# A change to a kernel

A Trainium2 kernel in raw Bass. Each change is traced through the code before it is run; then its result is given, and at the end why.

## The inputs

From the reference program:

~~~python
kernel_name = 'mk_prb_d2_jaxref_r8_741ee9'
~~~

The reference program's inputs, by name, type and shape:

~~~text
L0_attn_x: float32 [4, 1024, 128]
L0_attn_wq: float32 [128, 128]
L0_attn_bq: float32 [128]
L0_attn_wk: float32 [128, 128]
L0_attn_bk: float32 [128]
L0_attn_wv: float32 [128, 128]
L0_attn_bv: float32 [128]
L0_attn_wo: float32 [128, 128]
L0_attn_bo: float32 [128]
L0_ffn_router_w: float32 [7, 128]
L0_ffn_routing_bias: float32 [7]
L0_ffn_sw1: float32 [352, 128]
L0_ffn_sw2: float32 [128, 352]
L0_ffn_sw3: float32 [352, 128]
L0_ffn_ew1: float32 [7, 352, 128]
L0_ffn_ew2: float32 [7, 128, 352]
L0_ffn_ew3: float32 [7, 352, 128]
L1_attn_w_in: float32 [384, 128]
L1_attn_b_in: float32 [384]
L1_attn_w_out: float32 [128, 128]
L1_attn_b_out: float32 [128]
L1_ffn_theta: float32 [128, 128]
L1_ffn_phi: float32 [128, 128]
L1_ffn_theta_noise: float32 [128, 128]
L1_ffn_phi_noise: float32 [128, 128]
~~~

## The kernel

This version passes the check below. Parts that the changes do not touch are left out, as marked.

~~~python
from contextlib import ExitStack
import concourse.bass as bass
import numpy as np
from concourse import mybir
F32 = mybir.dt.float32
BF16 = mybir.dt.bfloat16
I32 = mybir.dt.int32
U32 = mybir.dt.uint32
ALU = mybir.AluOpType
ACT = mybir.ActivationFunctionType
AX = mybir.AxisListType.X
P = 128
B, N, D = 4, 1024, 128
H = 16
HD = D // H
NT = N // P
HEADS = B * H
GROUP = 4
GROUPS = HEADS // GROUP
PER_BATCH = H // GROUP
E, I = 7, 352
# ... lines 22 to 29 left out
SIDES = [slice(0, 64), slice(64, 128)]
# ... lines 31 to 58 left out
TWO_PI = [6.28125, 0.0019350051879882812, 3.0199159819e-07]
MAGIC = 12582912.0
HALVES = [slice(0, 512), slice(512, 1024)]
def bcast(ap, axis, n):
    return ap.unsqueeze(axis).to_broadcast([*ap.shape[:axis], n, *ap.shape[axis:]])
class Chain:
    def __init__(self, eng, sem, base=0):
        self.eng, self.sem, self.count = eng, sem, base
    def step(self, instruction):
        instruction.then_inc(self.sem, 1)
        self.count += 1
    def wait(self):
        self.eng.wait_ge(self.sem, self.count)
class Order:
    def __init__(self, full, free, tiles):
        self.full, self.free, self.tiles = full, free, tiles
        self.made, self.turn, self.slot, self.of = 0, [0] * len(free), 0, {}
    def again(self):
        new = Order(self.full, self.free, self.tiles)
        new.made, new.turn, new.slot, new.of = self.made, list(self.turn), self.slot, dict(self.of)
        return new
    def begin(self, pe, key, slot=None):
# ... lines 81 to 84 left out
        self.of[key] = (self.made, slot, self.turn[slot])
        self.made, self.turn[slot] = self.made + 1, self.turn[slot] + 1
        return self.tiles[slot]
    def filled(self, eng, key):
        made, slot, _ = self.of[key]
        eng.wait_ge(self.full, made + 1)
        return self.tiles[slot]
    def release(self, key):
        return self.free[self.of[key][1]]
    def emptied(self, eng, key):
        _, slot, turn = self.of[key]
        eng.wait_ge(self.free[slot], turn + 1)
    def all_free(self, eng):
        for slot, turn in enumerate(self.turn):
            if turn:
                eng.wait_ge(self.free[slot], turn)
def build(nc, d):
    with ExitStack() as ctx, ExitStack() as scores_ctx, ExitStack() as room:
        left = lambda n, s, t=F32: ctx.enter_context(nc.sbuf_tensor(n, s, t))
        right = lambda n, s, t=F32: room.enter_context(nc.sbuf_tensor(n, s, t, side="right"))
        sem = lambda n: nc.alloc_semaphore(name=n)
# ... lines 106 to 118 left out
        flag, within, counted_in = left("flag", [1, 1], I32), left("within", [P, 4]), left("counted_in", [1, 1])
        columns = left("columns", [P, 6])
        ones_col, power, bq0s, mcol, top, neg = (columns[:, i:i + 1] for i in range(6))
# ... lines 122 to 127 left out
        zeros = attg[:, :, :].rearrange("p t w -> p (t w)")
        scores = lambda n, s, t=F32: scores_ctx.enter_context(nc.sbuf_tensor(n, s, t))
        S = [scores(f"scores{i}", [P, CH * N]) for i in range(GROUP - 1)]
        with ExitStack() as own:
            setup = lambda n, s, t=F32: own.enter_context(nc.sbuf_tensor(n, s, t))
            ang, noise, turns = (setup(n, [P, 2, D]) for n in ("ang", "noise", "turns"))
# ... lines 134 to 139 left out
        with ExitStack() as own:
            late_room = lambda n, s, t=F32: own.enter_context(nc.sbuf_tensor(n, s, t))
            EX = [late_room(f"exp{i}", [P, 2, N]) for i in range(NT // 2)]
            X = [None] + [late_room(f"X{b}", [P, NT, D]) for b in range(1, B)]
# ... lines 144 to 146 left out
        early = packed("early", right)
        x0 = [right(f"x0_{i}", [P, NT, D]) for i in range(2)]
        xt0, qf0, kf0 = right("xt0", [P, N]), right("qf0", [P, N]), right("kf0", [P, N])
        qp0, kp0 = right("qp0", [P, 3, N], BF16), right("kp0", [P, 3, N], BF16)
        sq, sk = right("sq", [P, N]), right("sk", [P, N])
        sums, sump = right("sums", [64, N]), right("sump", [64, 3, N], BF16)
# ... lines 153 to 173 left out
        psum = lambda c, n, s: c.enter_context(nc.psum_tensor(n, s, F32))
        ring = [psum(ctx, f"ring{i}", [P, N]) for i in range(RING)]
        with ExitStack() as own:
            pvb = [psum(own, f"pvb{i}", [P, 512]) for i in range(2)]
        with ExitStack() as own:
            aux = psum(own, "aux", [P, N])
        angles_in, early_in, fixed_in, limit_in, rows_in, cs_stored = (
            sem(n) for n in ("angles_in", "early_in", "fixed_in", "limit_in", "rows_in", "cs_stored"))
        reduced, trig_done, filled_const, ones_made, ones_stored, places_clear, zeroed, scaled = (
            sem(n) for n in ("reduced", "trig_done", "filled_const", "ones_made", "ones_stored", "places_clear",
                             "zeroed", "scaled"))
        dve_steps, held, flag_ready = sem("dve_steps"), sem("held"), sem("flag_ready")
        pool_steps = sem("pool_steps")
        ring_full = sem("ring_full")
        ring_free = [sem(f"ring_free{i}") for i in range(RING + 1)]
        x_in, x_half = [sem(f"x_in{i}") for i in range(2)], sem("x_half")
        xg_stored = [sem(f"xg_stored{i}") for i in range(2)]
# ... lines 191 to 199 stand in the diff
        val_in = [sem(f"val_in{i}") for i in range(GROUP)]
        root_done, exp_done, pv_done, ot_ready, turned, rden_ready, att_ready, att_out = (
            sem(n) for n in ("root_done", "exp_done", "pv_done", "ot_ready", "turned", "rden_ready", "att_ready",
                             "att_out"))
        router_in, clipped, odds_ready, chosen, routed, tok_in, placed = (
            sem("r_" + n) for n in ("router_in", "clipped", "odds_ready", "chosen", "routed", "tok_in", "placed"))
        w_in, w_rest, xj_in, h1_done, gate_done, tanh_done, part_done, hid_done, y_out, y_stored = (
            sem("j_" + n) for n in ("w_in", "w_rest", "xj_in", "h1_done", "gate_done", "tanh_done", "part_done",
                                    "hid_done", "y_out", "y_stored"))
        late_in, X_in, at_in, ysh_in, yro_in = (sem("b_" + n) for n in ("late_in", "X_in", "at_in", "ysh_in", "yro_in"))
        based, att_added, shared_added, routed_added, var1, std1, xn1_ready, biased = (
            sem("b_" + n) for n in ("based", "att_added", "shared_added", "routed_added", "var", "std", "xn", "biased"))
        q_split1, k_split1, q_stored1, k_stored1, v1_out, mixed, mag_half = (
            sem("b_" + n) for n in ("q_split", "k_split", "q_stored", "k_stored", "v", "mixed", "mag_half"))
        zeroed1, exp1_done, summed, inv_done, w_done, weighed = (
            sem("a1_" + n) for n in ("zeroed", "exp", "summed", "inv", "w", "weighed"))
        stk1_in = [sem(f"stk1_in{i}") for i in range(GROUP)]
        mag_root, mag_added, f_added, out_done = (sem("f_" + n) for n in ("mag_root", "mag_added", "added", "out"))
        g_in, g_s, g_copied, g_root, g_max, g_exp, g_turn, g_pt, g_pv, g_rd, g_att, g_out, g_slot = (
            sem("g_" + n) for n in ("in", "s", "copied", "root", "max", "exp", "turn", "pt", "pv", "rd", "att",
                                    "out", "slot"))
        g1_in, g1_s, g1_max, g1_neg, g1_exp, g1_free = (
            sem("g1_" + n) for n in ("in", "s", "max", "neg", "exp", "free"))
        Q, K = 0, 1
        first_order = Order(ring_full, ring_free, [*(r[:] for r in ring), aux[:]])
# ... lines 225 to 230 left out
        def load_first_tokens(sp):
            for i, done in enumerate((x_in[0], x_half)):
                sp.dma_start(x0[0][:, 4 * i:4 * i + 4, :], rows_of("x", i * 4 * P, 4 * P)).then_inc(done, 16)
# ... lines 234 to 236 left out
        def store_stack(sp, layer, side, parts, b, done, lo=0, hi=P):
            dst = d[f"stack{layer}"][b * D + lo:b * D + hi]
            for part in range(3):
                n, r = 3 - part, PAIRS.index((0, part))
                src = bcast(parts[lo:hi, part, :], 1, n) if side == Q else parts[lo:hi, 0:n, :]
                sp.dma_start(dst[:, r:r + n, side, :], src).then_inc(done, 16)
        def store_sums(sp, b, done, lo=0, hi=H):
            sum_rows = d["sums0"][b * H + lo:b * H + hi]
            sp.dma_start(sum_rows[:, 0:3, 0, :], sump[lo:hi, :, :]).then_inc(done, 16)
            sp.dma_start(sum_rows[:, 3:6, 1, :], sump[32 + lo:32 + hi, :, :]).then_inc(done, 16)
        def store_prepared(sp, o, b):
            lo = GROUP if b == 0 else 0
            sp.wait_ge(q_split, b + 1)
            store_stack(sp, 0, Q, qp0, b, q_stored, lo * HD)
            o.emptied(sp, ("v0", b))
# ... lines 252 to 254 left out
            store_stack(sp, 0, K, kp0, b, k_stored, lo * HD)
        def store_prepared_sums(sp, b):
            sp.wait_ge(sump_ready, b + 1)
            store_sums(sp, b, sum_stored, GROUP if b == 0 else 0)
        def wait_prepared(sp, b):
            sp.wait_ge(q_stored, 48 * (b + 1))
            sp.wait_ge(k_stored, 48 * (b + 1))
            sp.wait_ge(sum_stored, 32 * (b + 1))
            sp.wait_ge(v_stored, 16 * (b + 1))
        def pe_turn0(pe, o, b):
            tile = o.begin(pe, ("turn0", b))
# ... lines 266 to 271 stand in the diff
            o.emptied(pe, ("turn0", b))
            for cols in HALVES:
                mm = nc.tensor.matmul(tile[:, cols], early["w" + name + "0"], xt0[:, cols], start=True, stop=True)
            mm.then_inc(ring_full, 1)
        def pe_value0(pe, o, b):
            tile = o.begin(pe, ("v0", b))
            for t in range(NT):
                mm = nc.tensor.matmul(tile[:, t * P:(t + 1) * P], xt0[:, t * P:(t + 1) * P], early["wv0"],
                                      start=True, stop=True)
            mm.then_inc(ring_full, 1)
        def pe_route0(pe, o, b):
            tile = o.begin(pe, ("route0", b))
            for t in range(NT):
                mm = nc.tensor.matmul(tile[:, t * 8:t * 8 + E], xt0[:, t * P:(t + 1) * P], early["rw"],
                                      start=True, stop=True)
            mm.then_inc(ring_full, 1)
        def pe_sums0(pe, o, b):
# ... lines 289 to 301 stand in the diff
                if b:
                    dve.wait_ge(xn_ready, NT * b)
            if t == 4 and b == 0:
                dve.wait_ge(x_half, 16)
            st = nc.vector.bn_stats(stats[:, t, :], x0[b % 2][:, t, :])
# ... lines 307 to 315 left out
        def pool_deviation(pool, n, ready, done):
            pool.wait_ge(ready, n + 1)
            nc.gpsimd.tensor_tensor(rstd[:], mv[:, :, 1], power.to_broadcast([P, NT]), ALU.pow).then_inc(done, 1)
        def normalise0(eng, which, b):
            eng.wait_ge(std_ready, b + 1)
            for t in range(NT):
                which.tensor_scalar(x0[b % 2][:, t, :], x0[b % 2][:, t, :], mv[:, t, 0:1], rstd[:, t:t + 1],
                                    ALU.subtract, ALU.mult).then_inc(xn_ready, 1)
        def dve_keep_turned0(dve, o, b):
            tile = o.filled(dve, ("turn0", b))
            nc.vector.tensor_copy(xt0[:], tile).then_inc(o.release(("turn0", b)), 1)
# ... lines 327 to 333 stand in the diff
            nc.vector.tensor_scalar(kf0[:], tile, early["bk0"], None, ALU.add).then_inc(o.release(("k0", b)), 1)
        def dve_keep_v0(dve, o, b):
            tile = o.filled(dve, ("v0", b))
            dve.wait_ge(v_stored, 16 * b) if b else dve.wait_ge(filled_const, 3)
            for t in range(NT):
                va = nc.vector.tensor_tensor(vt[:, :, t, 0:HD], tile[:, t * P:(t + 1) * P].rearrange("p (h e) -> p h e", e=HD),
                                             early["bv0"].rearrange("p (h e) -> p h e", e=HD), ALU.add)
            va.then_inc(o.release(("v0", b)), 1)
        def dve_keep_route0(dve, o, b):
            tile = o.filled(dve, ("route0", b))
            nc.vector.tensor_tensor(LG[:, b * NT:(b + 1) * NT, :], tile[:, 0:64].rearrange("p (t e) -> p t e", e=8)[:, :, 0:E],
                                    bcast(fixed["rb"], 1, NT), ALU.add).then_inc(o.release(("route0", b)), 1)
        def dve_keep_sums0(dve, o, b):
            tile = o.filled(dve, ("sums0", b))
            dve.wait_ge(sump_ready, b)
            nc.vector.tensor_copy(sums[:], tile[0:64, :]).then_inc(o.release(("sums0", b)), 1)
        def pool_split0(pool, chain, f, parts, done):
            chain.step(nc.gpsimd.tensor_copy(parts[:, 0, :], f))
            chain.wait()
            chain.step(nc.gpsimd.tensor_tensor(f, f, parts[:, 0, :], ALU.subtract))
            chain.wait()
# ... lines 355 to 368 stand in the diff
            nc.gpsimd.tensor_tensor(sq[:], qf0[:], qf0[:], ALU.mult)
            o.emptied(pool, ("k0", b))
            nc.gpsimd.tensor_tensor(sk[:], kf0[:], kf0[:], ALU.mult).then_inc(sq_ready, 1)
            pool.wait_ge(q_stored, 48 * b)
            pool_split0(pool, chain, qf0[:], qp0, q_split)
            pool.wait_ge(k_stored, 48 * b)
            pool_split0(pool, chain, kf0[:], kp0, k_split)
        def pool_sums0(pool, o, chain, b):
            o.emptied(pool, ("sums0", b))
            pool.wait_ge(sum_stored, 32 * b)
            pool_split0(pool, chain, sums[:], sump, sump_ready)
# ... lines 380 to 430 stand in the diff
            slot = place % 2
            if j == 0:
                pe.wait_ge(stk_in[slot], 64 * (2 * group + place // 2 + 1))
            tile = o.begin(pe, ("qk", group, place, j))
            for side, cols in zip(SIDES, HALVES):
                mm = nc.tensor.matmul(tile[:, cols], stk0[slot][side, K, j * P:(j + 1) * P], stk0[slot][side, Q, cols],
                                      start=True, stop=True)
            mm.then_inc(ring_full, 1)
        def pe_values0(pe, group, place, j):
            if j == 0:
# ... lines 441 to 445 left out
                else:
                    pe.wait_ge(filled_const, 2)
                pe.wait_ge(exp_done, GROUP * group + place + 1)
            for c in range(4):
                mm = nc.tensor.matmul(pvb[place % 2][32 * c:32 * c + VW, 0:256], val[place][:, j, :],
# ... lines 451 to 453 left out
        def pe_turn_out0(pe, group, place):
            pe.wait_ge(ot_ready, GROUP * group + place + 1)
            for t in range(2):
                mm = nc.tensor.transpose(pvb[place % 2][:, 256 + t * P:256 + (t + 1) * P],
                                         ot[:, t * P:(t + 1) * P], ident)
            mm.then_inc(turned, 1)
        def dve_keep_distances(dve, o, group, place, j):
# ... lines 461 to 463 left out
            elif place == GROUP - 1 and j == 0:
                dve.wait_ge(cs_stored, 16)
                dve.wait_ge(ones_stored, 32)
            nc.vector.tensor_scalar(S[place][:, j * N:(j + 1) * N], tile, 1e-12, None,
                                    ALU.max).then_inc(o.release(("qk", group, place, j)), 1)
        def dve_take_out(dve, group, place):
            dve.wait_ge(pv_done, CHG * group + (place + 1) * CH)
            nc.vector.tensor_copy(ot[:], pvb[place % 2][:, 0:256]).then_inc(ot_ready, 1)
        def dve_divide(dve, group, place):
# ... lines 473 to 476 left out
            nc.vector.reciprocal(rden[:, place, :], t[:, :, HD]).then_inc(rden_ready, 1)
            dve.wait_ge(rden_ready, GROUP * group + place + 1)
            nc.vector.tensor_tensor(attg[:, :, place * HD:(place + 1) * HD], t[:, :, 0:HD],
                                    bcast(rden[:, place, :], 2, HD), ALU.mult).then_inc(att_ready, 1)
# ... lines 481 to 494 left out
        def act_exp0(act, group, place):
            act.wait_ge(root_done, GROUP * group + place + 1)
            nc.scalar.activation(S[place][:], S[place][:], ACT.Exp, scale=-1.0).then_inc(exp_done, 1)
        def clear_places(sp):
            sp.wait_ge(filled_const, 1)
# ... lines 500 to 521 left out
        def act_odds(act):
            act.wait_ge(clipped, 1)
            nc.scalar.activation(pr, LG[:, :, :], ACT.Exp, scale=-1.0).then_inc(odds_ready, 1)
        def pe_rank(pe, o):
# ... lines 526 to 530 left out
            nc.tensor.matmul(tile[:, 512:512 + TOK * E], all_ones, one_hot, start=True, stop=True).then_inc(ring_full, 1)
# ... lines 532 to 573 left out
        def dve_keep_ranks(dve, o):
# ... lines 575 to 578 left out
            nc.vector.tensor_copy(run[0], counts).then_inc(o.release(("rank", 0)), 1)
# ... lines 580 to 666 left out
        def pe_tokens(pe, o, v):
# ... lines 668 to 671 left out
            mm.then_inc(ring_full, 1)
        def pe_up(pe, o, v, e):
# ... lines 674 to 678 left out
            for j in range(JOBS):
# ... lines 680 to 684 left out
                mm.then_inc(ring_full, 1)
        def pe_hidden(pe, o, v, i):
# ... lines 687 to 692 left out
            mm.then_inc(ring_full, 1)
        def pe_down(pe, o, v, e):
# ... lines 695 to 702 left out
            mm.then_inc(ring_full, 1)
        def dve_keep_tokens(dve, o, v):
            tile = o.filled(dve, ("tokens", v))
            nc.vector.tensor_copy(xjt[:], tile[:, 0:JOBS * P]).then_inc(o.release(("tokens", v)), 1)
        def dve_keep_up(dve, o, v):
            for j in range(JOBS):
# ... lines 709 to 711 left out
                nc.vector.tensor_tensor(gate[:, j, :], h1[:, j, :], tile[:, 512:512 + I],
                                        ALU.mult).then_inc(o.release(("up", v, j)), 1)
        def act_tanh(act, o, v):
            o.emptied(act, ("up", v, JOBS - 1))
            nc.scalar.activation(h1, h1, ACT.Tanh, scale=0.5).then_inc(tanh_done, 1)
        def pool_hidden(pool, v):
            n = v - FIRST_JOBS + 1
            pool.wait_ge(tanh_done, n)
            nc.gpsimd.tensor_tensor(h1, h1, gate[:, :, :], ALU.mult).then_inc(part_done, 1)
            pool.wait_ge(part_done, n)
            nc.gpsimd.tensor_tensor(gate[:, :, :], gate[:, :, :], h1, ALU.add).then_inc(hid_done, 1)
        def dve_keep_hidden(dve, o, v, i):
            tile = o.filled(dve, ("hidden", v, i))
            pair = slice(2 * i, min(2 * i + 2, JOBS))
            nc.vector.tensor_copy(ht[:, pair, :], tile.rearrange("p (j w) -> p j w", w=512)[:, 0:pair.stop - pair.start, 0:3 * P]
                                  ).then_inc(o.release(("hidden", v, i)), 1)
        def dve_keep_down(dve, o, v):
            tile = o.filled(dve, ("down", v))
            dve.wait_ge(y_stored, 16 * (v - FIRST_JOBS))
            nc.vector.tensor_copy(yj[:, :, :], tile[:, 0:JOBS * P].rearrange("p (j c) -> p j c", c=D)
                                  ).then_inc(o.release(("down", v)), 1)
# ... lines 733 to 855 left out
        def dve_split_k1(dve, o, chain, b, i):
# ... lines 857 to 866 left out
            if i == 3:
                nc.vector.tensor_tensor(kp1[:, 2, :], kf1, kp1[:, 1, :], ALU.subtract).then_inc(k_split1, 1)
        def pe_value1(pe, o, b, slot):
# ... lines 870 to 875 left out
            mm.then_inc(ring_full, 1)
            yield
        def dve_keep_v1(dve, o, b):
            tile = o.filled(dve, ("v1", b))
            nc.vector.tensor_tensor(V1[b][:, :, :], tile.rearrange("p (t c) -> p t c", c=D),
                                    bcast(late["bv1"], 1, NT), ALU.add).then_inc(o.release(("v1", b)), 1)
        def pe_mix(pe, o, b, i, slot):
# ... lines 883 to 888 left out
            mm.then_inc(ring_full, 1)
            yield
        def dve_square_mix(dve, o, b, i):
            tile = o.filled(dve, ("mix", b, i))
            dve.wait_ge(mag_half, 2 * b + i)
            parts = tile.rearrange("p (t a c) -> p t a c", a=2, c=D)
            nc.vector.tensor_copy(ri, parts).then_inc(o.release(("mix", b, i)), 1)
# ... lines 896 to 910 left out
        def load_stack1(sp, n, done):
            sp.dma_start(stk1[n % GROUP][0:SUM_ROW], d["stack1"][n * HD:(n + 1) * HD].rearrange("e r s t -> (e r) s t")
                         ).then_inc(done, 16)
# ... lines 914 to 918 left out
        def pe_scores1(pe, o, n, i):
# ... lines 920 to 922 left out
            scores1(tile, n % GROUP, i).then_inc(ring_full, 1)
        def act_exp1(act, o, n, i):
# ... lines 925 to 930 left out
            if sum_by_act(n, i):
                if n >= 2 * GROUP:
                    act.wait_ge(w_done, n // GROUP - 1)
                nc.scalar.activation(EX[i // 2][:, i % 2, :], tile, ACT.Exp, scale=SCALE1,
                                     accum_out=den[n // GROUP % 2][:, n % GROUP, i:i + 1]
                                     ).then_inc(o.release(("qk1", n, i)), 1)
            else:
                nc.scalar.activation(EX[i // 2][:, i % 2, :], tile, ACT.Exp, scale=SCALE1
                                     ).then_inc(o.release(("qk1", n, i)), 1)
# ... lines 940 to 947 left out
        def dve_weigh(dve, u, sums_ready, count):
            side, b = u % 2, u // PER_BATCH
            dve.wait_ge(sums_ready, count)
            nc.vector.reciprocal(wsum[side][:], den[side][:]).then_inc(inv_done, 1)
            dve.wait_ge(inv_done, u + 1)
            nc.vector.tensor_tensor(wsum[side][:], wsum[side][:], den[side][:], ALU.mult).then_inc(w_done, 1)
# ... lines 954 to 959 left out
        def pe_turn_end(pe, o, b, slot):
# ... lines 961 to 966 left out
            mm.then_inc(ring_full, 1)
            yield
        def dve_keep_end(dve, o, b):
            tile = o.filled(dve, ("fturn", b))
            nc.vector.tensor_copy(fatt[:], tile).then_inc(o.release(("fturn", b)), 1)
        def pe_project_end(pe, o, b, slot):
# ... lines 973 to 979 left out
            mm.then_inc(ring_full, 1)
            yield
        def dve_add_end(dve, o, b):
            tile = o.filled(dve, ("fwo", b))
            dve.wait_ge(biased, b + 1)
            nc.vector.tensor_tensor(X[b][:, :, :], X[b][:, :, :], tile.rearrange("p (t c) -> p t c", c=D),
                                    ALU.add).then_inc(o.release(("fwo", b)), 1)
        def pe_turn_last(pe, o, half, slot):
# ... lines 988 to 992 left out
            mm.then_inc(ring_full, 1)
        def dve_keep_last(dve, o, half):
            tile = o.filled(dve, ("fturn", B - 1, half))
            nc.vector.tensor_copy(fatt[:, HALVES[half]], tile[:, 0:512]).then_inc(o.release(("fturn", B - 1, half)), 1)
        def pe_project_last(pe, o, half):
# ... lines 998 to 1002 left out
            mm.then_inc(ring_full, 1)
        def dve_add_last(dve, o, half):
            tile = o.filled(dve, ("fwo", B - 1, half))
            tokens_of = X[B - 1][:, 4 * half:4 * half + 4, :]
            nc.vector.tensor_tensor(tokens_of, tokens_of, tile[:, 0:512].rearrange("p (t c) -> p t c", c=D), ALU.add
                                    ).then_inc(o.release(("fwo", B - 1, half)), 1)
# ... lines 1009 to 1026 left out
        def general0(eng, which):
# ... lines 1028 to 1031 left out
            with eng.Fori(0, GROUPS) as u:
                with eng.Fori(0, GROUP) as h:
                    n = u * GROUP + h
                    if which == "sp":
                        eng.wait_ge(g_att, NT * n + 1)
                        eng.wait_ge(zeroed, 2)
# ... lines 1038 to 1043 left out
                    if which == "pool":
                        eng.wait_ge(g_att, NT * (n + 1) + 1)
                        eng.dma_start(d["att0"][bass.ds(u, 1), :, bass.ds(h * HD, HD)]
                                      .rearrange("o (t p) w -> p (o t) w", p=P),
                                      attg[:, :, 0:HD]).then_inc(g_out, 16)
                        eng.wait_ge(g_out, 16 * (n + 1))
                        eng.sem_inc(g_slot, 1)
                    for i in range(NT) if which in ("pe", "act", "dve") else ():
# ... lines 1052 to 1070 left out
                        if which == "dve":
# ... lines 1072 to 1075 left out
                            nc.vector.tensor_reduce(mcol, S[0][:, 0:N], axis=AX, op=ALU.min).then_inc(g_max, 1)
# ... lines 1077 to 1079 left out
                            nc.vector.reciprocal(rden[:, 0, 0:1], pvb[0][:, HD:VW]).then_inc(g_rd, 1)
# ... lines 1081 to 1083 left out
                            nc.vector.tensor_scalar(attg[:, i, 0:HD], pvb[0][:, 0:HD], rden[:, 0, 0:1], None,
                                                    ALU.mult).then_inc(g_att, 1)
                        if which == "act":
# ... lines 1087 to 1089 left out
                            nc.scalar.activation(S[0][:, 0:N], S[0][:, 0:N], ACT.Exp, bias=mcol,
                                                 scale=-1.0).then_inc(g_exp, 1)
        def general1(eng, which, u):
            for h in range(GROUP):
# ... lines 1094 to 1099 left out
                for i in range(NT):
# ... lines 1101 to 1107 left out
                    if which == "dve":
                        eng.wait_ge(g1_s, k + 1)
                        nc.vector.tensor_reduce(top, ring[0][:], axis=AX, op=ALU.max).then_inc(g1_max, 1)
                        eng.wait_ge(g1_max, k + 1)
                        nc.vector.tensor_scalar(neg, top, -SCALE1, None, ALU.mult).then_inc(g1_neg, 1)
# ... lines 1113 to 1149 left out
        def count_turns(pool, steps):
            pool.wait_ge(angles_in, 64)
            steps.step(nc.gpsimd.tensor_tensor(ang[:, :, :], ang[:, :, :], noise[:, :, :], ALU.add))
            steps.wait()
            for i, quarter in ((0, 0.25), (1, 0.0)):
                steps.step(nc.gpsimd.tensor_scalar(turns[:, i, :], ang[:, i, :],
                                                   float(1 / (2 * np.pi)), quarter, ALU.mult, ALU.add))
            steps.wait()
# ... lines 1158 to 1170 stand in the diff
                                    ).then_inc(reduced, 1)
        orders = []
        block = ctx.enter_context(nc.Block())
# ... lines 1174 to 1194 stand in the diff
            def general(pe):
                o = general_order
                for b in range(1, B):
                    pe_turn0(pe, o, b)
                    for name in "qk":
                        pe_project0(pe, o, b, name)
# ... lines 1201 to 1226 left out
            def fast(pe):
# ... lines 1228 to 1276 left out
                for b in range(B):
                    for s in range(H * NT):
# ... lines 1279 to 1291 left out
                        if b + 1 < B:
# ... lines 1293 to 1318 left out
                            for i, start in enumerate(MIX_AT):
# ... lines 1320 to 1332 left out
        def _(sp):
            load_first_tokens(sp)
            sp.dma_start(fixed["full"][:], d["fixed_full"]).then_inc(fixed_in, 16)
            load_tokens(sp, first_order, 1)
            sp.wait_ge(ones_made, 1)
            for side, row in ((0, 0), (1, 3)):
                sp.dma_start(d["sums0"][:, row:row + 3, 1 - side, :],
# ... lines 1340 to 1352 stand in the diff
                clear_places(sp)
                for b in range(1, B):
                    if b > 1:
                        load_tokens(sp, o, b)
                    store_tokens(sp, b)
# ... lines 1358 to 1360 left out
                sp.wait_ge(ones_stored, 32)
# ... lines 1362 to 1387 left out
                sp.wait_ge(out_done, 16 * B)
            def fast(sp):
                o = fast_order
                def stack(n):
                    if n == GROUP or n % H == 0 and n:
# ... lines 1393 to 1403 stand in the diff
                    for place in range(GROUP):
                        o.filled(sp, ("qk", r, place, CH - 1))
                        n = r * GROUP + place
                        if n + 2 < HEADS:
                            stack(n + 2)
# ... lines 1409 to 1453 left out
                for n in range(HEADS):
# ... lines 1455 to 1464 left out
                    o.filled(sp, ("qk1", n, NT - 1))
# ... lines 1466 to 1472 left out
                for half in range(2):
                    o.emptied(sp, ("fwo", B - 1, half))
# ... lines 1475 to 1477 left out
        @block.scalar
        def _(act):
            act.dma_start(early["full"][:], d["early_full"]).then_inc(early_in, 16)
            act.dma_start(limit["full"][:], d["limit_full"]).then_inc(limit_in, 16)
            for i, (a, b) in enumerate((("theta", "theta_noise"), ("phi", "phi_noise"))):
# ... lines 1483 to 1490 stand in the diff
                                     ).then_inc(trig_done, 1)
            def general(act):
                sines(act)
                general0(act, "act")
                act_odds(act)
                for v in range(FIRST_JOBS, LAST_JOBS + 1):
                    act_tanh(act, general_order, v)
                act_magnitudes(act)
                for u in range(GROUPS):
# ... lines 1500 to 1510 stand in the diff
                        act_root(act, o, r, place) if r else act_first_root(act, o, place)
                    for place in range(GROUP):
                        if place == 2:
                            if r == FIRST_JOBS - 1:
# ... lines 1515 to 1525 left out
        def _(pool):
            rows = early["rows"]
# ... lines 1528 to 1531 left out
            nc.gpsimd.memset(ones_rows[:], 1.0).then_inc(ones_made, 1)
            for i in range(2):
                nc.gpsimd.memset(stk0[i][:].rearrange("r s t -> r (s t)").bitcast(F32), 0.0).then_inc(zeroed, 1)
            pool.wait_ge(pool_steps, 1)
# ... lines 1536 to 1541 stand in the diff
            def store_sines(pool):
                pool.wait_ge(trig_done, 1)
                pool.dma_start(d["cs"], cs0[:]).then_inc(cs_stored, 16)
            def general(pool):
                o, chain = general_order, Chain(pool, pool_steps, 1)
# ... lines 1547 to 1615 left out
        def _(dve):
            chain = Chain(dve, dve_steps)
            nc.vector.memset(ones_col, 1.0)
            nc.vector.memset(expert[:], 0)
            nc.vector.memset(zeros, 0.0).then_inc(filled_const, 1)
            for i in range(2):
                nc.vector.memset(pvb[i][:], 0.0)
            nc.vector.memset(vt[:].rearrange("p h t w -> p (h t) w")[:, :, HD], 1.0).then_inc(filled_const, 2)
            def measure0(chain, b):
                for t in range(NT):
                    dve_stats0(dve, chain, b, t)
                dve_variance(dve, chain, var_ready)
            dve.wait_ge(early_in, 16)
            dve.wait_ge(limit_in, 16)
            for i, biases in enumerate((early["full"][:, -2:], limit["full"][:, -2:])):
# ... lines 1631 to 1642 stand in the diff
            nc.vector.tensor_copy(masked[:], tile[:, 0:4 * P]).then_inc(first_order.release(("gram", 0)), 1)
            first_order.emptied(dve, ("gram", 0))
            chain.step(nc.vector.scalar_tensor_tensor(out=masked[:], in0=masked[:], scalar=-1.0, in1=masked[:],
                                                      op0=ALU.mult, op1=ALU.max))
            chain.wait()
            for i in range(4):
                piece = masked[:, i * P:(i + 1) * P]
                g = nc.vector.scalar_tensor_tensor(out=piece, in0=piece, scalar=1.0, in1=limit["heads"],
                                                   op0=ALU.mult, op1=ALU.mult, accum_out=row_sums[:, i:i + 1])
            chain.step(g)
            chain.wait()
            chain.step(nc.vector.tensor_tensor(row_sums[:], row_sums[:], bias_part[:], ALU.add))
            chain.wait()
            for layer in range(2):
                cols = slice(2 * layer, 2 * layer + 2)
# ... lines 1658 to 1665 stand in the diff
            chain.wait()
            nc.vector.tensor_copy(flag[:], counted_in[:]).then_inc(flag_ready, 1)
            dve_first(dve, first_order, chain)
            done = chain.count
            def finish_first(chain):
                dve.wait_ge(rows_in, 32)
                dve_keep_v0(dve, first_order, 0)
                dve_keep_route0(dve, first_order, 0)
# ... lines 1674 to 1699 left out
            def general(dve):
# ... lines 1701 to 1708 left out
                dve.wait_ge(ones_stored, 32)
# ... lines 1710 to 1830 left out
def kernel(L0_attn_x, L0_attn_wq, L0_attn_bq, L0_attn_wk, L0_attn_bk, L0_attn_wv, L0_attn_bv,
# ... lines 1832 to 1879 left out
    for layer in "01":
        d["stack" + layer] = nc.dram_tensor("stack" + layer, (HEADS * HD, len(PAIRS), 2, N), BF16,
                                            kind="Internal").ap()
    d["sums0"] = nc.dram_tensor("sum_rows0", (HEADS, 6, 2, N), BF16, kind="Internal").ap()
# ... lines 1884 to 1892 left out
~~~

## The check

Each version is built for the chip and then run in the instruction-level simulator with its race detector on. The run must end, and the outputs must be finite and agree with the reference within bounds. A version can fail by a data race, a semaphore race, a deadlock, NaN or inf, wrong values, a read of memory that it has not written, or a refusal by the build. The simulator fills memory that was never written with NaN and refuses most reads of bytes that still belong to an earlier tile.

## Change 1, to the kernel above

~~~diff
--- before.py
+++ after.py
@@ -191,9 +191,11 @@
         var_ready, std_ready, xn_ready = (sem(n) for n in ("var_ready", "std_ready", "xn_ready"))
         sq_ready, q_split, k_split, sump_ready = (
             sem(n) for n in ("sq_ready", "q_split", "k_split", "sump_ready"))
-        root_first, q_ready, k_ready, sk_ready, qr_ready, q_half, first_stored, ang_steps = (
-            sem(n) for n in ("root_first", "q_ready", "k_ready", "sk_ready", "qr_ready", "q_half", "first_stored",
-                             "ang_steps"))
+        root_first, gram_half, turn_half, q_heads, q_rest, k_heads, squares, sum_heads = (
+            sem(n) for n in ("root_first", "gram_half", "turn_half", "q_heads", "q_rest", "k_heads", "squares",
+                             "sum_heads"))
+        q_half, k_half, sum_half = (sem(n) for n in ("q_half", "k_half", "sum_half"))
+        first_q, first_k, first_sums, ang_steps = (sem(n) for n in ("first_q", "first_k", "first_sums", "ang_steps"))
         q_stored, k_stored, sum_stored, v_stored = (
             sem(n) for n in ("q_stored", "k_stored", "sum_stored", "v_stored"))
         stk_in = [sem(f"stk_in{i}") for i in range(2)]
@@ -266,6 +268,8 @@
             for t in range(NT):
                 pe.wait_ge(xn_ready, NT * b + t + 1)
                 mm = nc.tensor.transpose(tile[:, t * P:(t + 1) * P], x0[b % 2][:, t, :], ident)
+                if b == 0 and t == 3:
+                    mm.then_inc(turn_half, 1)
             mm.then_inc(ring_full, 1)
         def pe_project0(pe, o, b, name):
             tile = o.begin(pe, (name + "0", b))
@@ -289,13 +293,18 @@
             tile = o.begin(pe, ("sums0", b))
             if b:
                 pe.wait_ge(sq_ready, b)
-            else:
-                o.emptied(pe, ("q0", 0))
-                pe.wait_ge(sk_ready, 1)
-            for cols in HALVES:
+            for i, cols in enumerate(HALVES[::-1]):
+                if b == 0:
+                    pe.wait_ge(squares, i + 1)
                 nc.tensor.matmul(tile[0:32, cols], early["blk"][:, 0:32], sq[:, cols], start=True, stop=True)
+            for i, cols in enumerate(HALVES):
+                if b == 0:
+                    pe.wait_ge(squares, i + 3)
                 mm = nc.tensor.matmul(tile[32:64, cols], early["blk"][:, 32:64], sk[:, cols], start=True, stop=True)
             mm.then_inc(ring_full, 1)
+        def pe_busy(n):
+            for _ in range(n):
+                nc.tensor.matmul(pvb[0][:, 0:256], zeros[:, 0:P], zeros, start=True, stop=True)
         def dve_stats0(dve, chain, b, t):
             if t == 0:
                 dve.wait_ge(x_in[b % 2], 16 * (b // 2 + 1))
@@ -327,7 +336,7 @@
         def dve_keep_q0(dve, o, b):
             tile = o.filled(dve, ("q0", b))
             dve.wait_ge(q_split, b)
-            nc.vector.tensor_scalar(qf0[:], tile, -2.0, bq0s, ALU.mult, ALU.add).then_inc(o.release(("q0", b)), 1)
+            nc.vector.tensor_scalar(qf0[:], tile, bq0s, None, ALU.add).then_inc(o.release(("q0", b)), 1)
         def dve_keep_k0(dve, o, b):
             tile = o.filled(dve, ("k0", b))
             dve.wait_ge(k_split, b)
@@ -355,14 +364,6 @@
             chain.step(nc.gpsimd.tensor_copy(parts[:, 1, :], f))
             chain.wait()
             nc.gpsimd.tensor_tensor(parts[:, 2, :], f, parts[:, 1, :], ALU.subtract).then_inc(done, 1)
-        def dve_split(dve, chain, f, parts, done):
-            chain.step(nc.vector.tensor_copy(parts[:, 0, :], f))
-            chain.wait()
-            chain.step(nc.vector.tensor_tensor(f, f, parts[:, 0, :], ALU.subtract))
-            chain.wait()
-            chain.step(nc.vector.tensor_copy(parts[:, 1, :], f))
-            chain.wait()
-            nc.vector.tensor_tensor(parts[:, 2, :], f, parts[:, 1, :], ALU.subtract).then_inc(done, 1)
         def pool_qk0(pool, o, chain, b):
             o.emptied(pool, ("sums0", b - 1))
             o.emptied(pool, ("q0", b))
@@ -380,51 +381,87 @@
         def act_first(act, o):
             act.wait_ge(var_ready, 1)
             nc.scalar.activation(rstd[:], mv[:, :, 1], ACT.Sqrt).then_inc(root_first, 1)
-            tile = o.filled(act, ("turn0", 0))
-            for cols in HALVES:
-                cp = nc.scalar.activation(xt0[:, cols], tile[:, cols], ACT.Copy)
-            cp.then_inc(o.release(("turn0", 0)), 1)
+            act.wait_ge(turn_half, 1)
+            tile = o.tiles[o.of[("turn0", 0)][1]]
+            nc.scalar.activation(xt0[:, HALVES[0]], tile[:, HALVES[0]], ACT.Copy)
+            o.filled(act, ("turn0", 0))
+            nc.scalar.activation(xt0[:, HALVES[1]], tile[:, HALVES[1]], ACT.Copy
+                                 ).then_inc(o.release(("turn0", 0)), 1)
             act.wait_ge(scaled, 1)
             tile = o.filled(act, ("q0", 0))
-            nc.scalar.activation(qf0[:], tile, ACT.Identity, bias=bq0s, scale=-2.0)
-            nc.scalar.activation(qp0[:, 0, :], tile, ACT.Identity, bias=bq0s, scale=-2.0).then_inc(q_ready, 1)
-            nc.scalar.activation(sq[:], tile, ACT.Square, bias=bq0s, scale=-2.0).then_inc(o.release(("q0", 0)), 1)
-            act.wait_ge(k_ready, 1)
-            nc.scalar.activation(sk[:], kf0[:], ACT.Square).then_inc(sk_ready, 1)
-            act.wait_ge(qr_ready, 1)
+            for cols in HALVES:
+                nc.scalar.activation(qp0[:, 0, cols], tile[:, cols], ACT.Identity, bias=bq0s).then_inc(q_heads, 1)
+            nc.scalar.activation(sq[:, HALVES[1]], tile[:, HALVES[1]], ACT.Square, bias=bq0s).then_inc(squares, 1)
+            act.wait_ge(q_rest, 1)
+            nc.scalar.activation(sq[:, HALVES[0]], tile[:, HALVES[0]], ACT.Square, bias=bq0s).then_inc(squares, 1)
+            tile = o.filled(act, ("k0", 0))
+            nc.scalar.activation(sk[:, HALVES[0]], tile[:, HALVES[0]], ACT.Square, bias=early["bk0"]).then_inc(squares, 1)
+            act.wait_ge(k_heads, 1)
+            nc.scalar.activation(sk[:, HALVES[1]], tile[:, HALVES[1]], ACT.Square, bias=early["bk0"]).then_inc(squares, 1)
+            o.emptied(act, ("q0", 0))
             nc.scalar.activation(qp0[:, 1, :], qf0[:], ACT.Copy).then_inc(q_half, 1)
             tile = o.filled(act, ("sums0", 0))
-            nc.scalar.activation(sump[:, 0, :], tile[0:64, :], ACT.Copy)
-            nc.scalar.activation(sums[:], tile[0:64, :], ACT.Copy).then_inc(o.release(("sums0", 0)), 1)
+            for cols in HALVES:
+                nc.scalar.activation(sump[:, 0, cols], tile[0:64, cols], ACT.Copy).then_inc(sum_heads, 1)
+            o.emptied(act, ("k0", 0))
+            nc.scalar.activation(kp0[:, 1, :], kf0[:], ACT.Copy).then_inc(k_half, 1)
+            o.emptied(act, ("sums0", 0))
+            nc.scalar.activation(sump[:, 1, :], sums[:], ACT.Copy).then_inc(sum_half, 1)
         def pool_first(pool):
-            pool.wait_ge(q_ready, 1)
-            nc.gpsimd.tensor_tensor(qf0[:], qf0[:], qp0[:, 0, :], ALU.subtract).then_inc(qr_ready, 1)
             pool.wait_ge(q_half, 1)
             nc.gpsimd.tensor_tensor(qp0[:, 2, :], qf0[:], qp0[:, 1, :], ALU.subtract).then_inc(q_split, 1)
+            pool.wait_ge(q_split, 1)
+            store_stack(pool, 0, Q, qp0, 0, first_q, 0, GROUP * HD)
+        def dve_first_q(dve, o):
+            tile = o.filled(dve, ("q0", 0))
+            dve.wait_ge(q_heads, 1)
+            nc.vector.scalar_tensor_tensor(out=qf0[:, HALVES[0]], in0=tile[:, HALVES[0]], scalar=bq0s,
+                                           in1=qp0[:, 0, HALVES[0]], op0=ALU.add, op1=ALU.subtract).then_inc(q_rest, 1)
+            dve.wait_ge(squares, 1)
+            nc.vector.scalar_tensor_tensor(out=qf0[:, HALVES[1]], in0=tile[:, HALVES[1]], scalar=bq0s,
+                                           in1=qp0[:, 0, HALVES[1]], op0=ALU.add, op1=ALU.subtract
+                                           ).then_inc(o.release(("q0", 0)), 1)
         def dve_first(dve, o, chain):
             tile = o.filled(dve, ("k0", 0))
-            nc.vector.tensor_scalar(kf0[:], tile, early["bk0"], None, ALU.add).then_inc(k_ready, 1)
-            nc.vector.tensor_scalar(kp0[:, 0, :], tile, early["bk0"], None, ALU.add).then_inc(o.release(("k0", 0)), 1)
-            o.emptied(dve, ("k0", 0))
-            dve.wait_ge(sk_ready, 1)
-            chain.step(nc.vector.tensor_tensor(kf0[:], kf0[:], kp0[:, 0, :], ALU.subtract))
-            chain.wait()
-            chain.step(nc.vector.tensor_copy(kp0[:, 1, :], kf0[:]))
-            chain.wait()
+            nc.vector.tensor_scalar(kp0[:, 0, HALVES[1]], tile[:, HALVES[1]], early["bk0"], None, ALU.add
+                                    ).then_inc(k_heads, 1)
+            dve.wait_ge(squares, 3)
+            nc.vector.tensor_scalar(kp0[:, 0, HALVES[0]], tile[:, HALVES[0]], early["bk0"], None, ALU.add
+                                    ).then_inc(k_heads, 1)
+            dve.wait_ge(squares, 4)
+            dve.wait_ge(k_heads, 2)
+            nc.vector.scalar_tensor_tensor(out=kf0[:], in0=tile, scalar=early["bk0"], in1=kp0[:, 0, :],
+                                           op0=ALU.add, op1=ALU.subtract).then_inc(o.release(("k0", 0)), 1)
+            tile = o.filled(dve, ("sums0", 0))
+            for i, cols in enumerate(HALVES):
+                dve.wait_ge(sum_heads, i + 1)
+                rest = nc.vector.tensor_tensor(sums[:, cols], tile[0:64, cols], sump[:, 0, cols], ALU.subtract)
+            rest.then_inc(o.release(("sums0", 0)), 1)
+            dve.wait_ge(k_half, 1)
             nc.vector.tensor_tensor(kp0[:, 2, :], kf0[:], kp0[:, 1, :], ALU.subtract).then_inc(k_split, 1)
-            o.emptied(dve, ("sums0", 0))
-            chain.step(nc.vector.tensor_tensor(sums[:], sums[:], sump[:, 0, :], ALU.subtract))
-            chain.wait()
-            chain.step(nc.vector.tensor_copy(sump[:, 1, :], sums[:]))
-            chain.wait()
+            dve.wait_ge(sum_half, 1)
             nc.vector.tensor_tensor(sump[:, 2, :], sums[:], sump[:, 1, :], ALU.subtract).then_inc(sump_ready, 1)
         def load_stack0(sp, n, slot, done):
             for side in SIDES:
                 load_half_stack0(sp, n, side, slot, done)
         def load_half_stack0(eng, n, side, slot, done):
+            load_parts0(eng, n, side, slot, done)
+            load_sums0(eng, n, side, slot, done)
+        def load_parts0(eng, n, side, slot, done):
             eng.dma_start(stk0[slot][side.start:side.start + SUM_ROW],
                           d["stack0"][n * HD:(n + 1) * HD].rearrange("e r s t -> (e r) s t")).then_inc(done, 16)
+        def load_sums0(eng, n, side, slot, done):
             eng.dma_start(stk0[slot][side.start + SUM_ROW:side.start + ROWS], d["sums0"][n]).then_inc(done, 16)
+        def load_first_stack(eng, n):
+            eng.wait_ge(zeroed, 2)
+            eng.wait_ge(first_q, 48)
+            eng.wait_ge(first_k, 48)
+            for side in SIDES:
+                load_parts0(eng, n, side, n, stk_in[n])
+            eng.wait_ge(ones_stored, 32)
+            eng.wait_ge(first_sums, 32)
+            for side in SIDES:
+                load_sums0(eng, n, side, n, stk_in[n])
         def load_values(sp, n, place):
             sp.dma_start(val[place][:], d["v0"][n].rearrange("p (j w) -> p j w", w=VW)).then_inc(val_in[place], 16)
         def pe_scores0(pe, o, group, place, j):
@@ -1158,13 +1195,13 @@
             steps.step(nc.gpsimd.tensor_scalar(turns[:, :, :], turns[:, :, :], MAGIC, None, ALU.add))
             steps.wait()
             steps.step(nc.gpsimd.tensor_scalar(turns[:, :, :], turns[:, :, :], MAGIC, None, ALU.subtract))
+        def take_turns(pool, steps, size):
+            steps.step(nc.gpsimd.tensor_scalar(noise[:, :, :], turns[:, :, :], -size, None, ALU.mult))
+            steps.wait()
+            steps.step(nc.gpsimd.tensor_tensor(ang[:, :, :], ang[:, :, :], noise[:, :, :], ALU.add))
+            steps.wait()
         def reduce_angles(pool, steps):
-            steps.wait()
-            for size in TWO_PI:
-                steps.step(nc.gpsimd.tensor_scalar(noise[:, :, :], turns[:, :, :], -size, None, ALU.mult))
-                steps.wait()
-                steps.step(nc.gpsimd.tensor_tensor(ang[:, :, :], ang[:, :, :], noise[:, :, :], ALU.add))
-                steps.wait()
+            take_turns(pool, steps, TWO_PI[2])
             steps.step(nc.gpsimd.tensor_scalar(ang[:, 0, :], ang[:, 0, :], float(np.pi / 2), None, ALU.add))
             steps.wait()
             nc.gpsimd.tensor_scalar(ang[:, :, :], ang[:, :, :], 3.1415925, -3.1415925, ALU.min, ALU.max
@@ -1174,21 +1211,29 @@
         @block.tensor
         def _(pe):
             o = first_order
+            pe.wait_ge(filled_const, 3)
+            pe_busy(3)
             pe.wait_ge(early_in, 16)
             tile = o.begin(pe, ("gram", 0))
             for i, w in enumerate((early["wq0"], early["wk0"], limit["gq1"], limit["gk1"])):
                 if i == 2:
                     pe.wait_ge(limit_in, 16)
-                nc.tensor.matmul(tile[:, i * P:(i + 1) * P], w, w, start=True, stop=True)
+                mm = nc.tensor.matmul(tile[:, i * P:(i + 1) * P], w, w, start=True, stop=True)
+                if i == 1:
+                    mm.then_inc(gram_half, 1)
             pe.wait_ge(held, 1)
             nc.tensor.matmul(tile[:, 512:516], limit["heads"], sizes[:], start=True, stop=True).then_inc(ring_full, 1)
+            pe_busy(5)
             pe.wait_ge(fixed_in, 16)
             pe_turn0(pe, o, 0)
+            pe_busy(1)
+            pe.wait_ge(scaled, 1)
             pe_project0(pe, o, 0, "q")
+            pe_project0(pe, o, 0, "k")
             tile = o.begin(pe, ("count", 0), AUX)
             pe.wait_ge(held, 2)
-            nc.tensor.matmul(tile[0:1, 0:4], ones_col, within[:], start=True, stop=True).then_inc(ring_full, 1)
-            pe_project0(pe, o, 0, "k")
+            nc.tensor.matmul(tile[0:1, 512:516], ones_col, within[:], start=True, stop=True).then_inc(ring_full, 1)
+            pe_busy(1)
             pe_sums0(pe, o, 0)
             pe_value0(pe, o, 0)
             pe_route0(pe, o, 0)
@@ -1340,13 +1385,15 @@
                              ones_rows[:].rearrange("n (r t) -> n r t", r=3)).then_inc(ones_stored, 16)
             def store_first(sp):
                 sp.wait_ge(k_split, 1)
-                store_stack(sp, 0, K, kp0, 0, first_stored, 0, GROUP * HD)
+                store_stack(sp, 0, K, kp0, 0, first_k, 0, GROUP * HD)
                 sp.wait_ge(sump_ready, 1)
-                store_sums(sp, 0, first_stored, 0, GROUP)
+                store_sums(sp, 0, first_sums, 0, GROUP)
             def general(sp):
                 o = general_order
                 store_first(sp)
-                sp.wait_ge(first_stored, 128)
+                sp.wait_ge(first_q, 48)
+                sp.wait_ge(first_k, 48)
+                sp.wait_ge(first_sums, 32)
                 store_tokens(sp, 0)
                 store_prepared(sp, o, 0)
                 store_prepared_sums(sp, 0)
@@ -1393,11 +1440,7 @@
                         wait_prepared(sp, n // H)
                     load_stack0(sp, n, n % 2, stk_in[n % 2])
                 store_first(sp)
-                sp.wait_ge(zeroed, 2)
-                sp.wait_ge(ones_stored, 32)
-                sp.wait_ge(first_stored, 128)
-                for n in range(2):
-                    load_half_stack0(sp, n, SIDES[0], n, stk_in[n])
+                load_first_stack(sp, 0)
                 store_prepared(sp, o, 0)
                 store_prepared_sums(sp, 0)
                 for r in range(GROUPS):
@@ -1483,8 +1526,6 @@
                 act.dma_start(ang[:, i, :], d[a]).then_inc(angles_in, 16)
                 act.dma_start(noise[:, i, :], d[b]).then_inc(angles_in, 16)
             act_first(act, first_order)
-            act.wait_ge(q_split, 1)
-            store_stack(act, 0, Q, qp0, 0, first_stored, 0, GROUP * HD)
             def sines(act):
                 act.wait_ge(reduced, 1)
                 nc.scalar.activation(cs0[:].rearrange("p (a c) -> p a c", a=2), ang[:, :, :], ACT.Sin
@@ -1500,11 +1541,7 @@
                     general1(act, "act", u)
             def fast(act):
                 o = fast_order
-                act.wait_ge(zeroed, 2)
-                act.wait_ge(ones_stored, 32)
-                act.wait_ge(first_stored, 128)
-                for n in range(2):
-                    load_half_stack0(act, n, SIDES[1], n, stk_in[n])
+                load_first_stack(act, 1)
                 sines(act)
                 for r in range(GROUPS):
                     for place in range(GROUP):
@@ -1536,6 +1573,9 @@
             pool.wait_ge(xn_ready, NT)
             angle_chain = Chain(pool, ang_steps)
             count_turns(pool, angle_chain)
+            angle_chain.wait()
+            for size in TWO_PI[:2]:
+                take_turns(pool, angle_chain, size)
             pool_first(pool)
             pool.wait_ge(sump_ready, 1)
             reduce_angles(pool, angle_chain)
@@ -1631,12 +1671,13 @@
                 size = nc.vector.scalar_tensor_tensor(out=sizes[:, 2 * i:2 * i + 2], in0=biases, scalar=-1.0, in1=biases,
                                                       op0=ALU.mult, op1=ALU.max)
             size.then_inc(held, 1)
+            dve.wait_ge(gram_half, 1)
+            nc.vector.tensor_scalar(early["wq0"], early["wq0"], -2.0, None, ALU.mult)
+            nc.vector.tensor_scalar(bq0s, early["bq0"], -2.0, None, ALU.mult).then_inc(scaled, 1)
             measure0(chain, 0)
             dve.wait_ge(root_first, 1)
             nc.vector.reciprocal(rstd[:], rstd[:]).then_inc(std_ready, 1)
             normalise0(dve, nc.vector, 0)
-            dve.wait_ge(early_in, 16)
-            nc.vector.tensor_scalar(bq0s, early["bq0"], -2.0, None, ALU.mult).then_inc(scaled, 1)
             tile = first_order.filled(dve, ("gram", 0))
             nc.vector.scalar_tensor_tensor(out=bias_part[:], in0=tile[:, 512:516], scalar=1.0 / 16.0, in1=sizes[:],
                                            op0=ALU.mult, op1=ALU.mult)
@@ -1658,8 +1699,9 @@
                 fits = nc.vector.tensor_scalar(within[:, cols], row_sums[:, cols], GRAM, LIMITS[layer], ALU.mult,
                                                ALU.is_le)
             fits.then_inc(held, 1)
+            dve_first_q(dve, first_order)
             tile = first_order.filled(dve, ("count", 0))
-            nc.vector.tensor_reduce(counted_in[:], tile[0:1, 0:4], axis=AX, op=ALU.add
+            nc.vector.tensor_reduce(counted_in[:], tile[0:1, 512:516], axis=AX, op=ALU.add
                                     ).then_inc(first_order.release(("count", 0)), 1)
             first_order.emptied(dve, ("count", 0))
             chain.step(nc.vector.tensor_scalar(counted_in[:], counted_in[:], 4.0 * P - 0.5, None, ALU.is_lt))
~~~

### Trace

1. Hunks in order.
 - Semaphores: q_ready, k_ready, sk_ready, qr_ready and first_stored go. gram_half, turn_half, q_heads, q_rest, k_heads, squares, sum_heads, q_half, k_half, sum_half, first_q, first_k and first_sums stand in the list.
 - pe_turn0: increment of turn_half at t=3. pe_sums0: per-half waits on squares. New pe_busy writes pvb[0][:, 0:256].
 - dve_keep_q0 loses the -2.0. dve_split is removed.
 - act_first, pool_first, dve_first are rewritten, act_first and dve_first by halves; dve_first_q is new. The first Q store moves from ACT to Pool.
 - Stack loads: SP fills slot 0, ACT slot 1.
 - Angles: two of three take_turns move earlier.
 - PE: busy matmuls, k0 before count, count at columns 512:516. DVE scales wq0 in place after gram_half.

2. Do ring indices survive the PE reorder? made runs gram 0, turn0 1, q0 2, k0 3, count 4, sums0 5, and the ring_full increments come in that order. Count has its own slot AUX. dve_first_q waits 3, k0's readers 4, the count reduce 5, sums0's readers 6. The numbers agree.

3. pe_busy operands: zeros is attg flattened, 8 tokens by 4 heads by 8 = 256 wide, so [128,128] by [128,256] gives [128,256], inside one bank. The writers are the DVE memsets; PE waits `filled_const, 3`, reached only by the vt memset that follows the zeros and pvb memsets. The products are 0, so pvb keeps the zeros.

4. aux and pvb live in successive ExitStacks, so they share two banks: aux 0:512 is pvb[0], 512:1024 is pvb[1]. Does `pe_busy(1)` after count collide with the DVE reduce? The reduce now reads `tile[0:1, 512:516]`, bank of pvb[1]; busy writes pvb[0]. Different banks, so the PSUM collision rule in the Trainium skill (bank × quadrant) is not met. Later pvb writes follow the branch on flag, which DVE makes after the reduce. attg is overwritten only after PE output (dve_divide, general0), thus after all busy reads.

5. In-place wq0. Could gram still be reading it? gram_half is on matmul i=1, which follows i=0; matmuls complete in program order in the Trainium skill. DVE waits `gram_half, 1`, scales wq0, then bq0s increments scaled; PE waits `scaled, 1` before q0. For b≥1 the weight is scaled already and keep_q0 only adds bq0s. Gram of layer 0 used the unscaled weight. Cycle? gram_half needs filled_const 3 and early_in only; held 1 precedes DVE's wait. No cycle forms.

6. turn0: ACT reads half 0 after turn_half (t=3 done) while PE writes t=4..7 in the other bank; ACT then waits filled for half 1. The sole call with b=0 makes turn_half reach 1.

7. q0 banks. ACT reads half 0, then half 1 (q_heads 1, 2), then Square half 1 (squares 1). DVE reads half 0 after q_heads 1, while ACT is in half 1. ACT's Square half 0 waits q_rest; DVE half 1 waits squares 1. These pairs stay on opposite banks. DVE's second read of qp0 head needs q_heads 2: ACT's Square half 1 follows it. But DVE releases q0 perhaps while ACT still squares half 0: who refills that slot? With three double-bank ring tiles (six banks beside aux) it is v0, issued after pe_sums0, which waits squares up to 4. That ordering protects the tile.

8. k0 banks. ACT Square half 0 (squares 3) beside DVE half 1 (k_heads 1). ACT half 1 waits k_heads 1; DVE half 0 waits squares 3. The full DVE read waits squares 4 and `k_heads, 2`, which also orders kp0 part 0. bk0 on ACT: loaded by early_in, seen through DVE's scaled. Ordered.

9. sums0: squares 1 is sq half 1, 2 sq half 0, 3 sk half 0, 4 sk half 1; `HALVES[::-1]` for sq matches i+1, and HALVES for sk matches i+3. ACT copies half 0, half 1; DVE subtracts half 0 after sum_heads 1 and half 1 after 2. Different banks again.

10. Deadlock walk: DVE reaches held 2, then dve_first_q (q0 needs ACT's xt0, scaled and turn0's release). q_rest frees ACT; squares 1 was already raised. k0 needs gram's release, which masked's copy gave earlier. Count needs held 2. Then squares 2, 3, k_heads 1, squares 4, k0 release. ACT q_half, sums0 filled, sum_heads 2, k0 emptied, k_half; DVE sums release, k_split; ACT sum_half; DVE sump_ready. Each wait has an earlier producer.

11. Splits: ACT waits emptied q0 before copying qf0; Pool waits q_half; qp0 part 2 then increments q_split, and Pool waits 1 before its three DMAs. The heads were written by ACT before q_half. BF16 to BF16 involves no cast. scalar_tensor_tensor takes one PSUM input, one SBUF input and a [P,1] F32 scalar: legal, as only one tensor comes from PSUM.

12. Buffer reuse at b=1: Pool waits q_stored 48, raised by SP DMAs issued after SP waited first_q 48, first_k 48 and first_sums 32, in both general and load_first_stack. The first store of rows 0:32 is therefore finished before qp0 is overwritten. kp0 and sump are protected by the same waits.

13. Loads: per slot two load_parts0 and two load_sums0, 4×16 = 64, which is what pe_scores0 expects at place 0 and 1. Parts wait zeroed 2, first_q and first_k; sums rows wait ones_stored 32 and first_sums 32. SP's later stack(2) and stack(3) come after all these waits on SP, and slot 1's next load follows qk of place 1. Nothing can meet an early count. ACT's wait needs SP's store_first, which comes before SP's own load, so no cross wait.

14. Angles: angle_chain.wait follows count_turns' last step, and each take_turns ends with a wait, so noise and ang are not overwritten under a reader. Sizes 0, 1, then 2 in reduce_angles: same arithmetic. Uses of removed names in unprinted lines cannot be checked; semaphore growth is seven.

15. Weighed: no fault was found in the values, banks, counts or waits. The riskiest new access is ACT's Square of q0 half 0 after DVE may have released the tile, closed by `pe.wait_ge(squares, i + 3)` before v0; next is count beside pe_busy, closed by columns 512:516. The version is expected to pass.

Verdict before the run: it passes the check (chance of passing: 86 in 100).

### Result

The version passed the check.

## Why change 1 passed

A near version failed with a data race:

~~~text
PsumBankConflict: PSUM bank conflict (core 0): DVE READ(ring2) and the earlier Activation READ(ring2) both use PSUM bank 4, partitions 0-31, and nothing orders them: the earlier instruction is Activation instruction #11 and engine DVE is only synchronized with Activation instructions through #10.
Prior Instruction I-14811 : ACT Activation out=[dt.float32@sq_set:[[1024, 128], [1, 1024]]] in=[dt.float32@ring2_set:[[1024, 128], [1, 1024]], dt.float32@columns_set+2:[[6, 128], [1, 1]], 1, 0] func=ActivationFunctionType.Square  update:S[squares]++1
[cut]
~~~

From that version to this one (the hunks that bear on the fault; 2 others are left out):

~~~diff
--- before.py
+++ after.py
@@ -390,12 +390,18 @@
             act.wait_ge(scaled, 1)
             tile = o.filled(act, ("q0", 0))
-            nc.scalar.activation(qp0[:, 0, :], tile, ACT.Identity, bias=bq0s).then_inc(q_ready, 1)
-            nc.scalar.activation(sq[:], tile, ACT.Square, bias=bq0s).then_inc(squares, 1)
+            for cols in HALVES:
+                nc.scalar.activation(qp0[:, 0, cols], tile[:, cols], ACT.Identity, bias=bq0s).then_inc(q_heads, 1)
+            nc.scalar.activation(sq[:, HALVES[1]], tile[:, HALVES[1]], ACT.Square, bias=bq0s).then_inc(squares, 1)
+            act.wait_ge(q_rest, 1)
+            nc.scalar.activation(sq[:, HALVES[0]], tile[:, HALVES[0]], ACT.Square, bias=bq0s).then_inc(squares, 1)
             tile = o.filled(act, ("k0", 0))
-            nc.scalar.activation(sk[:], tile, ACT.Square, bias=early["bk0"]).then_inc(squares, 1)
+            nc.scalar.activation(sk[:, HALVES[0]], tile[:, HALVES[0]], ACT.Square, bias=early["bk0"]).then_inc(squares, 1)
+            act.wait_ge(k_heads, 1)
+            nc.scalar.activation(sk[:, HALVES[1]], tile[:, HALVES[1]], ACT.Square, bias=early["bk0"]).then_inc(squares, 1)
             o.emptied(act, ("q0", 0))
             nc.scalar.activation(qp0[:, 1, :], qf0[:], ACT.Copy).then_inc(q_half, 1)
             tile = o.filled(act, ("sums0", 0))
-            nc.scalar.activation(sump[:, 0, :], tile[0:64, :], ACT.Copy).then_inc(sum_head, 1)
+            for cols in HALVES:
+                nc.scalar.activation(sump[:, 0, cols], tile[0:64, cols], ACT.Copy).then_inc(sum_heads, 1)
             o.emptied(act, ("k0", 0))
             nc.scalar.activation(kp0[:, 1, :], kf0[:], ACT.Copy).then_inc(k_half, 1)
@@ -409,18 +415,27 @@
         def dve_first_q(dve, o):
             tile = o.filled(dve, ("q0", 0))
-            dve.wait_ge(q_ready, 1)
-            nc.vector.scalar_tensor_tensor(out=qf0[:], in0=tile, scalar=bq0s, in1=qp0[:, 0, :],
-                                           op0=ALU.add, op1=ALU.subtract).then_inc(o.release(("q0", 0)), 1)
+            dve.wait_ge(q_heads, 1)
+            nc.vector.scalar_tensor_tensor(out=qf0[:, HALVES[0]], in0=tile[:, HALVES[0]], scalar=bq0s,
+                                           in1=qp0[:, 0, HALVES[0]], op0=ALU.add, op1=ALU.subtract).then_inc(q_rest, 1)
+            dve.wait_ge(squares, 1)
+            nc.vector.scalar_tensor_tensor(out=qf0[:, HALVES[1]], in0=tile[:, HALVES[1]], scalar=bq0s,
+                                           in1=qp0[:, 0, HALVES[1]], op0=ALU.add, op1=ALU.subtract
+                                           ).then_inc(o.release(("q0", 0)), 1)
         def dve_first(dve, o, chain):
             tile = o.filled(dve, ("k0", 0))
-            chain.step(nc.vector.tensor_scalar(kp0[:, 0, :], tile, early["bk0"], None, ALU.add))
-            chain.wait()
-            dve.wait_ge(squares, 2)
+            nc.vector.tensor_scalar(kp0[:, 0, HALVES[1]], tile[:, HALVES[1]], early["bk0"], None, ALU.add
+                                    ).then_inc(k_heads, 1)
+            dve.wait_ge(squares, 3)
+            nc.vector.tensor_scalar(kp0[:, 0, HALVES[0]], tile[:, HALVES[0]], early["bk0"], None, ALU.add
+                                    ).then_inc(k_heads, 1)
+            dve.wait_ge(squares, 4)
+            dve.wait_ge(k_heads, 2)
             nc.vector.scalar_tensor_tensor(out=kf0[:], in0=tile, scalar=early["bk0"], in1=kp0[:, 0, :],
                                            op0=ALU.add, op1=ALU.subtract).then_inc(o.release(("k0", 0)), 1)
             tile = o.filled(dve, ("sums0", 0))
-            dve.wait_ge(sum_head, 1)
-            nc.vector.tensor_tensor(sums[:], tile[0:64, :], sump[:, 0, :], ALU.subtract
-                                    ).then_inc(o.release(("sums0", 0)), 1)
+            for i, cols in enumerate(HALVES):
+                dve.wait_ge(sum_heads, i + 1)
+                rest = nc.vector.tensor_tensor(sums[:, cols], tile[0:64, cols], sump[:, 0, cols], ALU.subtract)
+            rest.then_inc(o.release(("sums0", 0)), 1)
             dve.wait_ge(k_half, 1)
             nc.vector.tensor_tensor(kp0[:, 2, :], kf0[:], kp0[:, 1, :], ALU.subtract).then_inc(k_split, 1)
~~~

The change could most easily have broken where ScalarE and VectorE read the same projection tile at once. The rule is the PSUM page's: two different engines on one bank × quadrant collide, read against read included, and the simulator's message applies it.

In the near version ACT squared the whole q0 tile, `nc.scalar.activation(sq[:], tile, ACT.Square, bias=bq0s)`, while DVE had waited only `dve.wait_ge(q_ready, 1)`, raised by the Identity before it. The message names that Square, writing `sq_set` from `ring2_set` and raising `squares`, as ACT #11, with DVE ordered only through #10. The DVE reader is cut off; likely it is the whole-tile read in `dve_first_q`.

Here the tile is walked by 512-column banks. DVE takes half 0 after `dve.wait_ge(q_heads, 1)`, when ACT has only half 1 left until `act.wait_ge(q_rest, 1)`. DVE takes half 1 after `dve.wait_ge(squares, 1)`, by which time ACT's half-1 reads are done, and ACT's last Square is on half 0. `k_heads`, `squares` 3 and 4, and `sum_heads` do the same for k0 and sums0.

On a chip. No chip run of this version is shown, and a pass in the simulator leaves that open.

The trace in hindsight. The forecast was right. Step 7 decided it: it walked `q_heads`, `squares` and `q_rest` bank by bank and found the two engines always on opposite halves, which is where the near version failed; steps 8 and 9 did the same for k0 and sums0.

Recounted: squares reaches 4 (two q halves, two k halves), q_heads 2, k_heads 2, and each first stack load gives 4 × 16 = 64.

Step 7's slot for v0 assumes three ring tiles; `RING` is not printed, and `begin`'s slot choice is left out. Step 4's statement that aux and pvb share banks rests on the two successive `ExitStack` blocks. The pass does not show which slot v0 took or where aux and pvb lie; it shows only that the simulator found no conflict there.

To carry over. When ScalarE and VectorE both read one PSUM tile, check for each pair of reads that the two are ordered (here by a semaphore) or that they lie in different banks or quadrants; a wait on the earlier instruction of the same engine does not cover the next one.
